# A change to a kernel

A Trainium2 kernel in raw Bass. Each change is traced through the code before it is run; then its result is given, and at the end why.

## The inputs

The reference program's inputs, by name, type and shape:

~~~text
L0_attn_query: float32 [1, 1024, 256]
L0_attn_kv_k: float32 [32, 128, 256]
L0_attn_kv_v: float32 [32, 128, 256]
L0_attn_Wq: float32 [256, 256]
L0_attn_Wo: float32 [256, 256]
L0_ffn_router_w: float32 [8, 256]
L0_ffn_w1: float32 [8, 256, 64]
L0_ffn_w2: float32 [8, 64, 256]
L0_ffn_w3: float32 [8, 256, 64]
L0_c: float32 [1, 256]
L0_wmod: float32 [256, 1536]
L1_attn_key: float32 [2, 256, 256]
L1_attn_value: float32 [2, 256, 256]
L1_attn_Wqkv: float32 [768, 256]
L1_attn_Wproj: float32 [256, 256]
L1_attn_bproj: float32 [256]
L1_ffn_ln1_w: float32 [256]
L1_ffn_ln2_w: float32 [256]
L1_ffn_wq: float32 [256, 2048]
L1_ffn_wk: float32 [256, 2048]
L1_ffn_wv: float32 [256, 2048]
L1_ffn_wo: float32 [2048, 256]
L1_ffn_gate_w: float32 [16, 256]
L1_ffn_eg_w: float32 [16, 176, 256]
L1_ffn_eu_w: float32 [16, 176, 256]
L1_ffn_ed_w: float32 [16, 256, 176]
L1_ffn_sg_w: float32 [352, 256]
L1_ffn_su_w: float32 [352, 256]
L1_ffn_sd_w: float32 [256, 352]
L1_c: float32 [1, 256]
L1_wmod: float32 [256, 1536]
~~~

## The kernel

This version passes the check below. Parts that the changes do not touch are left out, as marked.

~~~python
from contextlib import ExitStack
import numpy as np
import concourse.bass as bass
from concourse import mybir
F32 = mybir.dt.float32
BF16 = mybir.dt.bfloat16
F32R = mybir.dt.float32r
ALU = mybir.AluOpType
ACT = mybir.ActivationFunctionType
AX = mybir.AxisListType
P = 128
T = 1024
# ... lines 13 to 33 left out
    def sb(self, name, shape, dt=F32):
        return self.ctx.enter_context(self.nc.sbuf_tensor(f"{self.tag}_{name}", shape, dt))
    def sem(self, name):
        self.sems.append(self.nc.alloc_semaphore(name=f"{self.tag}_{name}"))
        return self.sems[-1]
# ... lines 39 to 49 left out
class Merge:
    PARTS = ((0, 8, 0), (8, DIRECT[0], 1))
    PIECES = ((0, 8), (8, 12), (12, DIRECT[0]))
    STEPS = 20
    PAIRS = 12
    def __init__(self, room, psum, ident, o_dram, den_dram, o_stored, o_full, o_out, s1_free, chunks, o, w_dram, gate, x, bias_dram=None):
        self.psum, self.ident, self.o_dram, self.den_dram, self.w_dram = psum, ident, o_dram, den_dram, w_dram
        self.o_stored, self.o_full, self.o_out, self.s1_free, self.chunks = o_stored, o_full, o_out, s1_free, chunks
        self.o, self.gate, self.x, self.bias_dram = o, gate, x, bias_dram
        sb, sem = room.sb, room.sem
# ... lines 60 to 73 left out
        self.w_clear, self.w_loaded, self.w_gated, self.sel_ready = sem("w_clear"), sem("w_loaded"), sem("w_gated"), sem("sel_ready")
# ... lines 75 to 77 left out
    def rows(self, n):
        lo, hi, c = self.PARTS[n]
        return slice(0, HD * (hi - lo))
    def den_rows(self, n):
        lo, hi, c = self.PARTS[n]
        return slice(0, 8 * (hi - lo))
    def place(self, lo, hi):
        n = 0 if lo < self.PARTS[0][1] else 1
        first = self.PARTS[n][0]
# ... lines 87 to 90 left out
        for lo, hi in self.PIECES + ((DIRECT[0], H),):
# ... lines 92 to 95 left out
    def store(self, sp, u):
        h, half = u // 2, u % 2
        lo, hi = next(piece for piece in self.PIECES if piece[0] <= h < piece[1])
# ... lines 99 to 104 left out
    def store_reciprocals(self, sp, n):
        lo, hi, c = self.PARTS[n]
# ... lines 107 to 112 left out
        for lo, hi in self.PIECES:
# ... lines 114 to 116 left out
    def load_den(self, sp, lo, hi):
# ... lines 118 to 120 left out
        by_row = self.piece_dram(lo, hi).rearrange("(g r) h (c n) -> r (h c) g n", r=32, n=P)
# ... lines 122 to 128 left out
    def add_den(self, pool, n):
        rows = self.den_rows(n)
        pool.wait_ge(self.den_loaded[n], 16 * (1 + n))
        for g in (1, 2, 3):
            if g > 1:
                pool.wait_ge(self.den_steps[n], g - 1)
            first = self.den4[rows, n, 0, :] if g == 1 else self.den[rows, n, :]
            pool.tensor_tensor(self.den[rows, n, :], first, self.den4[rows, n, g, :], ALU.add).then_inc(self.den_steps[n], 1)
        pool.wait_ge(self.den_steps[n], 3)
    def add_sums(self, pool, n, strips):
        rows, c = self.rows(n), self.PARTS[n][2]
        pool.wait_ge(self.sums_loaded[n], 64 * (1 + n))
        for g in strips:
            if g > 1:
                pool.wait_ge(self.sum_steps[n], g - 1)
            first = self.o4[rows, c, 0, :] if g == 1 else self.o[rows, c, :]
# ... lines 145 to 168 left out
    def select(self, dve):
        by_strip = self.ident[:, :].rearrange("p (g r) -> p r g", r=32)
        for n in range(2):
            dve.tensor_reduce(self.w_direct[:, n, D:D + 1], by_strip[:, HD:HD + 1, :], AX.X, ALU.add).then_inc(self.sel_ready, 1)
# ... lines 173 to 180 left out
    def add_out(self, dve, k):
        bank = k % 4
# ... lines 183 to 185 left out
        if self.is_pair(k):
            i = k - self.PAIRS
            dve.wait_ge(self.out_free, 8 + 2 * i + 2 if i < 2 else 2 * i + 2)
            dve.tensor_tensor(self.x[:, 2 * i:2 * i + 2, :], self.x[:, 2 * i:2 * i + 2, :],
                              self.psum[:, bank, :].rearrange("p (a n) -> p a n", n=D), ALU.add).then_inc(self.out_free, 1)
            return
        t = self.tile_of(k)
        dve.reciprocal(self.rec_token[:, k:k + 1], self.psum[:, bank, D:D + 1]).then_inc(self.token_ready, 1)
# ... lines 194 to 196 left out
        dve.scalar_tensor_tensor(self.x[:, t, :], self.psum[:, bank, 0:D], self.rec_token[:, k:k + 1], self.x[:, t, :],
                                 ALU.mult, ALU.add).then_inc(self.out_free, 1)
    def product(self, pe, k):
        bank = k % 4
        if k == 0:
            pe.wait_ge(self.s1_free, self.chunks)
            pe.wait_ge(self.w_gated, 2)
            pe.wait_ge(self.sel_ready, 2)
        if k >= 4:
            pe.wait_ge(self.out_free, k - 3)
        if self.is_pair(k):
            i = k - self.PAIRS
            if i == 0:
                for ready in self.o_ready:
                    pe.wait_ge(ready, 1)
            deep = self.rows(1)
            for a in range(2):
                token, out = slice((2 * i + a) * P, (2 * i + a + 1) * P), self.psum[:, bank, a * D:(a + 1) * D]
                pe.matmul(out, self.o[:, 0, token], self.w[:, 0, :], start=(a == 0), stop=False)
                mm = pe.matmul(out, self.o[deep, 1, token], self.w[deep, 1, :], start=False, stop=(a == 1))
            mm.then_inc(self.out_full, 1)
            return
        t, n = self.tile_of(k), int(k >= 8)
        pe.wait_ge(self.o_full, 2 * DIRECT[n] + t // 4 + 1)
        pe.matmul(self.psum[:, bank, 0:D + 1], self.o_out[:, 2 * n + t // 4, (t % 4) * P:(t % 4 + 1) * P], self.w_direct[:, n, :],
                  start=True, stop=True).then_inc(self.out_full, 1)
class Attention:
    def __init__(self, nc, ctx, psum, ident, ident_bf, tag, nkt, nb, o_dram, k_dram=None, v_dram=None, v_sb=None):
        self.nc, self.psum, self.ident, self.ident_bf, self.nkt, self.nb = nc, psum, ident, ident_bf, nkt, nb
# ... lines 226 to 239 left out
        sb, sem = room.sb, room.sem
# ... lines 241 to 243 left out
        self.k_rows = sb("k_rows", [P, nb, self.per_strip], F32R)
        self.q_rows = sb("q_rows", [P, nb, T], F32R)
# ... lines 246 to 249 left out
        self.zeros = sb("zeros", [P, nkt * HD], F32)
        self.one = sb("one", [P, 1], F32)
# ... lines 252 to 256 left out
        self.k_set = sem("k_set")
        self.k_loaded = sem("k_loaded")
        self.k_high = sem("k_high")
        self.k_split = sem("k_split")
        self.q_loaded = [sem(f"q_loaded{b}") for b in range(nb)]
        self.v_loaded = sem("v_loaded")
        self.v_ready = sem("v_ready")
        self.zeros_ready = sem("zeros_ready")
        self.table_loaded = sem("table_loaded")
# ... lines 266 to 273 left out
        self.q_set = sem("q_set")
# ... lines 275 to 299 left out
    def load_k(self, sp, h):
        keys = self.k_dram[HD * h:HD * h + HD, :]
        for n in range(2):
            part = keys[:, n * self.per_strip:(n + 1) * self.per_strip]
            at = STRIP * n
            for row in range(0, MROW, HD):
                sp.dma_start(self.k_in[at + row:at + row + HD, :], part).then_inc(self.k_loaded, 16)
    def load_v(self, sp, h):
        sp.dma_start(self.v_in[:, :], self.v_dram[h, :, :]).then_inc(self.v_loaded, 16)
    def split_keys(self, pool, h):
        b = h % self.nb
        pool.wait_ge(self.k_loaded, 96 * (h + 1))
        pool.tensor_tensor(self.k_rows[:, b, :], self.k_in[:, :], self.zeros[:, 0:1].broadcast_to([P, self.per_strip]),
                           ALU.add).then_inc(self.k_high, 1)
# ... lines 314 to 319 left out
    def copy_v(self, pool, h):
        b = h % self.nb
        if self.v_sb is None:
# ... lines 323 to 326 left out
        if h >= self.nb:
# ... lines 328 to 335 stand in the diff
        pool.memset(self.v_ext[:, :, :, HD:HD + 1], 1.0).then_inc(self.v_const, 1)
    def first_keys(self, pool):
        pool.memset(self.k_in[:, :], 1.0).then_inc(self.k_set, 1)
# ... lines 339 to 353 stand in the diff
        raw = self.v_sb is None
        first_heads = min(nb, 3)
        in_slots = sum(len(self.steps_after(u, g)) for u in range(us) for g in range(groups))
        def heads_split(u):
            return min(H, self.early + u + 1, nb + u // 2)
# ... lines 359 to 369 stand in the diff
            got = first_heads
            if raw:
# ... lines 372 to 378 left out
            sent = self.early + 1 if raw else H
            for u in range(2 * DIRECT[0]):
                sp.wait_ge(self.o_full, u + 1)
                merge.store(sp, u)
# ... lines 383 to 389 stand in the diff
                    self.load_k(sp, sent)
# ... lines 391 to 412 left out
            if front is not None:
                sp.wait_ge(front.extra_loaded, 16)
        @block.gpsimd
        def _(pool):
            def split_max(u):
# ... lines 418 to 425 left out
                pool.tensor_tensor(bf[:, :, :, MROW], neg, zero, ALU.add).then_inc(self.max_steps, 1)
# ... lines 427 to 429 left out
                pool.tensor_tensor(bf[:, :, :, MROW + 1], rest, zero, ALU.add).then_inc(self.max_steps, 1)
# ... lines 431 to 433 left out
            pool.wait_ge(self.zeros_ready, 1)
# ... lines 435 to 443 left out
            else:
                split_max(0)
                pool.wait_ge(projection.v_taken, TT)
# ... lines 447 to 476 left out
        def _(pe):
            def first_wait(n):
# ... lines 479 to 481 left out
                if c == 0 and u % 2 == 0:
                    h = u // 2
                    pe.wait_ge(self.q_loaded[h % nb], 16 * q_loads * (h // nb + 1))
# ... lines 485 to 504 left out
            def turn_maxima(u):
                b, half, bank = (u // 2) % nb, u % 2, self.bank_of(self.turn_at)
# ... lines 507 to 536 left out
            def slot(u, g):
                j = group * g
                one = u * steps + 2 * g + ahead
# ... lines 540 to 542 left out
                if one < self.chunks:
                    first_wait(one)
                    first_half(one, 1)
                    first_half(one, 0).then_inc(self.s1_full, 1)
# ... lines 547 to 557 left out
                for k in steps_here[:1]:
                    merge.product(pe, k)
# ... lines 560 to 563 left out
                elif u > 0:
                    pv_group(u - 1, groups - 1)
# ... lines 566 to 577 stand in the diff
            if front is not None:
                front.banks_free(pe)
# ... lines 580 to 584 left out
            for k in range(in_slots, merge.STEPS):
                merge.product(pe, k)
        @block.vector
        def _(dve):
# ... lines 589 to 605 left out
            dve.tensor_copy(self.ident_r[:, :], self.ident[:, :]).then_inc(self.turn_const, 1)
# ... lines 607 to 629 left out
        def _(act):
            def put_row(u):
# ... lines 632 to 646 stand in the diff
            act.wait_ge(self.table_loaded, 1)
            put_row(0)
            for u in range(us):
                for j in range(nkt):
# ... lines 651 to 656 left out
                    act.activation(self.probs[:, p % self.pring, :], psum[:, self.bank_of(self.filling(j)), :],
                                   ACT.Exp).then_inc(self.exp_done, 1)
LN_EPS = 1e-5
RMS_EPS = 1e-6
class Front:
# ... lines 662 to 665 left out
    def __init__(self, room, psum, space, ident, ident_bf, mod_col, mod_row, gates, x, h_t, wq):
        self.psum, self.ident, self.ident_bf, self.mod_col, self.mod_row, self.gates = psum, ident, ident_bf, mod_col, mod_row, gates
        self.x, self.h_t, self.wq = x, h_t, wq
        space = space[:, :, :, :].rearrange("p c g t -> p (c g t)")
        self.wmod = space[:, 0:24 * D].rearrange("p (l c n) -> p l c n", l=2, c=DC)
        self.xn = space[:, 24 * D:(24 + TT) * D].rearrange("p (t n) -> p t n", n=D)
        sb, sem = room.sb, room.sem
        self.c = sb("c", [P, 2 * DC])
        self.c_exp = sb("c_exp", [P, 2 * DC])
# ... lines 675 to 680 stand in the diff
        self.var = sb("var", [P, TT])
        self.rstd = sb("rstd", [P, TT])
# ... lines 683 to 685 left out
        self.w_loaded = [sem(f"w_loaded{i}") for i in range(3)]
        self.exp_ready, self.silu_steps, self.ones_ready, self.wide_ready = (sem(n) for n in ("exp_ready", "silu_steps", "ones_ready", "wide_ready"))
# ... lines 688 to 695 left out
    def register(self, block, attention, c_dram, wmod_dram, ident_dram, x_dram, extra_dram, extra, wq_dram):
        first = 2 * D
        @block.sync
        def _(sp):
# ... lines 700 to 713 stand in the diff
        @block.gpsimd
        def _(pool):
# ... lines 716 to 727 stand in the diff
                    pe.wait_ge(self.even_ready, t // 2 + 1)
                else:
                    pe.wait_ge(self.odd_ready, t // 2 + 1)
                for c in range(DC):
                    mm = pe.transpose(self.psum[:, 2 * c + t // 4, (t % 4) * P:(t % 4 + 1) * P],
                                      self.xn[:, t, c * P:(c + 1) * P], self.ident[:, :])
# ... lines 734 to 737 left out
        def _(dve):
            done = [0]
            def step(ins, n=1):
# ... lines 741 to 746 stand in the diff
            dve.wait_ge(self.silu_steps, 1)
            dve.reciprocal(self.c_exp[:, :], self.c_exp[:, :]).then_inc(self.silu_steps, 1)
# ... lines 749 to 760 left out
            dve.tensor_scalar(self.var[:, :], self.mv[:, :, 1], LN_EPS, None, ALU.add).then_inc(self.var_ready, 1)
            dve.wait_ge(self.cols_full, 1)
            dve.tensor_copy(self.mod_col[:, 0:2], self.psum[:, self.COL_BANK, 0:2]).then_inc(self.cols_taken, 1)
            dve.tensor_scalar(self.mod_col[:, 2:4], self.psum[:, self.COL_BANK, 2:4], 1.0, None, ALU.add).then_inc(self.cols_taken, 1)
# ... lines 765 to 771 left out
        @block.scalar
        def _(act):
# ... lines 774 to 780 stand in the diff
                act.activation(self.c_wide[:, i, :], self.ones[:, :], ACT.Identity, scale=self.c_silu[:, i:i + 1]).then_inc(self.wide_ready, 1)
            act.wait_ge(self.id_loaded, 16)
            act.activation(self.ident_bf[:, :], self.ident[:, :], ACT.Copy).then_inc(self.id_cast, 1)
# ... lines 784 to 811 left out
    def later_products(self, pe, n):
# ... lines 813 to 818 left out
        layer = (self.COLS if kind == "col" else self.ROWS)[i][0]
        pe.wait_ge(self.w_loaded[1 + layer], 16)
# ... lines 821 to 826 stand in the diff
        act.wait_ge(self.later_full, 1)
# ... lines 828 to 835 left out
    def make_gates(self, pool, spare):
# ... lines 837 to 841 left out
        pool.tensor_scalar(spare[:, :], spare[:, :], -1.0, None, ALU.add).then_inc(self.gate_steps, 1)
# ... lines 843 to 849 left out
def load_all(eng, loads, loaded):
    for dst, src in loads:
        eng.dma_start(dst, src).then_inc(loaded, 16)
    if loads:
        eng.wait_ge(loaded, 16 * len(loads))
def keep_busy(pe, psum, ident_bf, n):
    for _ in range(n):
        pe.matmul(psum[:, 7, 0:P], ident_bf[:, :], ident_bf[:, :], start=True, stop=True)
def normalise(nc, psum, tag, x, ident, rms, scale_col, bias_col, h_t, h_bf=None, scale_row=None, bias_row=None,
              h_nat=None, loads=(), busy=None):
    two = scale_row is not None
    with ExitStack() as ctx:
# ... lines 862 to 873 left out
        block = r.block()
# ... lines 875 to 878 left out
        def _(dve):
# ... lines 880 to 884 left out
            def statistics(src, rms, eps, nth):
# ... lines 886 to 897 left out
                dve.tensor_scalar(var[:, :], v, eps, None, ALU.add).then_inc(var_ready, 1)
# ... lines 899 to 906 left out
            if two:
# ... lines 908 to 912 left out
                for t in range(TT):
                    dve.wait_ge(steps, done[0] - TT + t + 1)
                    dve.scalar_tensor_tensor(h_nat[:, t, :], xs[:, t, :], rstd[:, t:t + 1], bias_row, ALU.mult,
                                             ALU.add).then_inc(steps, 1)
# ... lines 917 to 940 left out
        def _(act):
# ... lines 942 to 944 left out
            for i in range(2):
                act.wait_ge(turned, 4 * i + 4)
                for c in range(DC):
                    act.activation(h_t[:, c, i * 512:(i + 1) * 512], psum[:, 2 * c + i, :], ACT.Identity,
                                   scale=scale_col[:, c:c + 1],
                                   bias=bias_col[:, c:c + 1] if bias_col is not None else 0.0).then_inc(taken, 1)
            act.wait_ge(taken, 4)
class Projection:
    def __init__(self, room, psum, h_t, w, names, highs, lows, v_sb=None):
        self.psum, self.h_t, self.w, self.names, self.highs, self.lows, self.v_sb = psum, h_t, w, names, highs, lows, v_sb
        sem = room.sem
        self.full, self.high_done, self.low_done = sem("full"), sem("high_done"), sem("low_done")
        self.v_full, self.v_taken = (sem("v_full"), sem("v_taken")) if v_sb is not None else (None, None)
        self.pieces = [(i, c, half) for c in range(DC) for i in range(len(highs)) for half in range(2)]
# ... lines 959 to 964 stand in the diff
                pe.wait_ge(self.low_done, n - 3)
            if front is not None:
                front.tokens_ready(pe, half)
# ... lines 968 to 971 left out
    def value_products(self, pe, t):
        if t >= 4:
            pe.wait_ge(self.v_taken, t - 3)
        else:
            pe.wait_ge(self.low_done, len(self.pieces) - 3 + t)
        for k in range(DC):
            mm = pe.matmul(self.psum[:, 4 + t % 4, 0:D], self.h_t[:, k, t * P:(t + 1) * P], self.w[:, k, self.names - 1, :],
                           start=(k == 0), stop=(k == DC - 1))
        mm.then_inc(self.v_full, 1)
    def banks_free(self, pe):
        if self.v_sb is not None:
# ... lines 983 to 991 stand in the diff
    def values(self, act):
        for t in range(self.tiles):
# ... lines 994 to 996 left out
    def low_parts(self, dve):
        for n, (i, c, half) in enumerate(self.pieces):
            cut = slice(half * 512, (half + 1) * 512)
            dve.wait_ge(self.high_done, n + 1)
            dve.scalar_tensor_tensor(self.lows[i][:, c, cut], self.psum[:, 4 + n % 4, :], 0.25 if i == 0 else 1.0, self.highs[i][:, c, cut],
                                     ALU.mult, ALU.subtract).then_inc(self.low_done, 1)
def route(nc, psum, tag, h_t, w, ident, ident_bf, n_exp, top, n_rows, cw_dram=None, cw_sb=None):
    with ExitStack() as ctx:
# ... lines 1005 to 1014 left out
        block = r.block()
# ... lines 1016 to 1035 left out
        def _(act):
            act.wait_ge(less_ready, 1)
            act.activation(e[:, :, :], s[:, :, :], ACT.Exp).then_inc(exp_ready, 1)
# ... lines 1039 to 1072 left out
def experts_low(nc, psum, h_bf, w_in, w2_in, cw_t, ident, ident_bf, gate, x):
    ff, hid = 64, 512
    mt = hid // P
    with ExitStack() as ctx:
# ... lines 1077 to 1088 left out
        add = r.sb("add", [P, 2, 2 * D])
# ... lines 1090 to 1093 left out
        block = r.block()
# ... lines 1095 to 1181 left out
def add_gated(dve, psum, bank, y_full, add, add_done, gate, x, x_done):
    for i in range(TT // 2):
# ... lines 1184 to 1190 left out
        dve.tensor_tensor(x[:, 2 * i:2 * i + 2, :], x[:, 2 * i:2 * i + 2, :],
                          add[:, i % 2, :].rearrange("p (a n) -> p a n", n=D), ALU.add).then_inc(x_done, 1)
    dve.wait_ge(x_done, TT // 2)
FH, FD = 16, 128
EXPERTS, TOP, HIDDEN = 16, 6, 176
# ... lines 1196 to 1198 left out
PARTS = [(0, 0), (0, 1), (1, 0)]
FF_SCALE = 1.0 / float(np.sqrt(np.float32(FD)))
def wide_attention(nc, psum, t_t, qk_in, wv_in, wo_in, qk_dram, wv_dram, wo_dram, mask_dram, ident, x2):
# ... lines 1202 to 1206 left out
    slots = TT
# ... lines 1208 to 1210 left out
    with ExitStack() as ctx:
# ... lines 1212 to 1216 left out
        q_t = r.sb("q_t", [P, 2, 2, T], F32R)
        k_t = r.sb("k_t", [P, 2, 2, T], F32R)
        v = r.sb("v", [P, 2, TT, 2, FD], F32R)
        probs = r.sb("probs", [P, 2, T])
# ... lines 1221 to 1235 stand in the diff
        turned, pt_hi, pt_lo = r.sem("turned"), r.sem("pt_hi"), r.sem("pt_lo")
        av_full, ao_hi, ao_lo = r.sem("av_full"), r.sem("ao_hi"), r.sem("ao_lo")
        rec_done, wo_full, wo_taken = r.sem("rec_done"), r.sem("wo_full"), r.sem("wo_taken")
        block = r.block()
        def bank_pair(i):
            return psum[:, 2 * (i % 2):2 * (i % 2) + 2, :].rearrange("p a n -> p (a n)")
        def walk(eng, slot):
            many = 4 * slots
# ... lines 1244 to 1277 left out
        def _(sp):
            sp.dma_start(mask[:, :], mask_dram).then_inc(mask_loaded, 16)
            def load(dst, src, loaded):
                sp.dma_start(dst[:, :], src).then_inc(loaded, 16)
# ... lines 1282 to 1296 left out
        def _(pool):
            def split(it, n, each, parts, par, src, size, loaded, hi, lo, used=None):
                if n >= 1:
                    pool.wait_ge(loaded, it * (16 * each) + 16 * n)
                if used:
                    pool.wait_ge(*used)
                pool.tensor_tensor(parts[:, par, 0, :], src[:, :], zero[:, :].broadcast_to([P, size]), ALU.add).then_inc(hi, 1)
                pool.wait_ge(hi, it * each + (n + 1))
                pool.tensor_tensor(parts[:, par, 1, :], src[:, :], parts[:, par, 0, :], ALU.subtract).then_inc(lo, 1)
# ... lines 1306 to 1328 left out
        def _(pe):
            def product(out, left, right, first, last):
                for n, (a, b) in enumerate(PARTS):
                    mm = pe.matmul(out, left(a), right(b), start=(first and n == 0), stop=(last and n == len(PARTS) - 1))
                return mm
            def project(it, count, what, h, part, bank=6):
# ... lines 1335 to 1344 left out
                if what == "v":
                    for n in range(2):
                        t = 2 * part + n
                        for k in range(DC):
                            mm = product(psum[:, bank, n * 2 * FD:(n + 1) * 2 * FD], lambda a: t_parts[:, a, k, t * P:(t + 1) * P],
                                         lambda b: wv[:, 0, b, k * 2 * FD:(k + 1) * 2 * FD], k == 0, k == DC - 1)
                mm.then_inc(proj_full, 1)
            def scores(it, h, i):
                par, n = h % 2, (i + 1) * P
                if 8 * h + i >= 2:
                    pe.wait_ge(exp_done, it * (2 * slots) + (slots * h + i - 1))
                if i == 0 or i == 4:
                    pe.wait_ge(proj_lo, it * pieces + max(pieces_to("q", h, i // 4), pieces_to("k", h, i // 4)))
# ... lines 1358 to 1365 stand in the diff
                    if h > 0 or i > 4 * part:
                        pe.wait_ge(pt_lo, it * (2 * turned_head) + (turned_to(h, i - 1, part) if i > 4 * part else turned_to(h - 1, slots - 1, part)))
                    for j in range(4 * part, min(4 * part + 4, i + 1)):
                        mm = pe.transpose(psum[:, 4 + part, (j % 4) * P:(j % 4 + 1) * P],
                                          probs[:, i % 2, j * P:(j + 1) * P], ident[:, :])
                    mm.then_inc(turned, 1)
            def times_v(it, h, half):
                par = h % 2
                if h > 0 or half > 0:
                    pe.wait_ge(wo_taken, it * (2 * slots) + (slots * h + 4 * half))
# ... lines 1376 to 1378 left out
                for j in range(n):
                    lo = max(0, (j - 4 * half) * P)
                    mm = product(psum[:, 7, lo:512], lambda a: v[:, a, j, par, :], lambda b: p_t[half][:, b, j, lo:512], j == 0, j == n - 1)
                mm.then_inc(av_full, 1)
            def times_wo(it, h, pair):
                par = h % 2
                if pair % 2 == 0:
                    pe.wait_ge(ao_lo, it * 4 + (2 * h + pair // 2 + 1))
                else:
                    pe.wait_ge(wo_taken, it * (2 * slots) + (slots * h + 2 * pair))
# ... lines 1389 to 1406 left out
            pe.wait_ge(t_lo, DC)
# ... lines 1408 to 1414 stand in the diff
                return v[:, part, 2 * at:2 * at + 2, :, :].rearrange("p t h n -> p (t h n)")
            return (q_t if what == "q" else k_t)[:, h % 2, part, at * 512:(at + 1) * 512]
        def turned_of(i, bank, part):
            return p_t[i // 4][:, part, 4 * bank:min(4 * bank + 4, i + 1), (i % 4) * P:(i % 4 + 1) * P]
        def turned_from(i, bank):
            n = min(4, i + 1 - 4 * bank)
            return psum[:, 4 + bank, 0:n * P].rearrange("p (j n) -> p j n", n=P)
        @block.scalar
        def _(act):
            def take_projection(it, count, what, h, at, bank=6):
# ... lines 1425 to 1427 left out
            def take_turned(it, h, i):
                for bank in range(turned_banks(i)):
                    act.wait_ge(turned, it * (2 * turned_head) + turned_to(h, i, bank))
                    act.activation(turned_of(i, bank, 0), turned_from(i, bank), ACT.Copy).then_inc(pt_hi, 1)
            def slot(it, p, n):
# ... lines 1433 to 1440 left out
                if tile:
                    h, i = tile
                    act.wait_ge(max_ready, it * (2 * slots) + (slots * h + i + 1))
# ... lines 1444 to 1453 left out
        def _(dve):
# ... lines 1455 to 1458 left out
            def add_wo(it, h, pair):
                par = h % 2
                dve.wait_ge(wo_full, it * slots + (4 * h + pair + 1))
                if pair % 2 == 0:
                    dve.wait_ge(rec_done, it * 4 + (2 * h + pair // 2 + 1))
                for n in range(2):
                    t = 2 * pair + n
                    dve.scalar_tensor_tensor(x2[:, t, :], psum[:, 7, n * D:(n + 1) * D], rec[:, par, t:t + 1],
                                             x2[:, t, :], ALU.mult, ALU.add).then_inc(wo_taken, 1)
            def invert(it, h, half):
                dve.wait_ge(exp_done, it * (2 * slots) + (slots * h + 4 * (half + 1)))
                cut = slice(4 * half, 4 * (half + 1))
                dve.reciprocal(rec[:, h % 2, cut], den[:, h % 2, cut]).then_inc(rec_done, 1)
            def take_turned(it, h, i):
                for bank in range(turned_banks(i)):
                    dve.wait_ge(pt_hi, it * (2 * turned_head) + turned_to(h, i, bank))
                    dve.tensor_tensor(turned_of(i, bank, 1), turned_from(i, bank), turned_of(i, bank, 0), ALU.subtract).then_inc(pt_lo, 1)
            def slot(it, p, n):
                tile, piece, past, use = tile_of(p - 1, n), piece_in(p - 1, n), tile_of(p - 3, n), bank7(p - 1, n)
# ... lines 1478 to 1483 stand in the diff
                    take_projection(it, *piece)
# ... lines 1485 to 1496 left out
                    dve.tensor_tensor(t_parts[:, 1, c, cut], t_t[:, c, cut], t_parts[:, 0, c, cut], ALU.subtract).then_inc(t_lo, 1)
# ... lines 1498 to 1505 stand in the diff
    n_pos = 2 * UT
# ... lines 1507 to 1509 left out
    with ExitStack() as ctx:
# ... lines 1511 to 1521 left out
        w_loaded = [r.sem(f"w_loaded{i}") for i in range(2)]
# ... lines 1523 to 1528 left out
        block = r.block()
# ... lines 1530 to 1538 left out
        def _(sp):
            for n in range(UT):
                par = n % 2
                if n >= 2:
                    sp.wait_ge(dn_lo, n - 1)
                if n >= 1:
                    sp.dma_start(gu_in[:, par, :], gu_dram[n]).then_inc(w_loaded[par], 16)
                    sp.dma_start(dn_in[:, par, :], down_dram[n]).then_inc(w_loaded[par], 16)
                if n >= 2:
                    sp.wait_ge(hid_done, 2 * n - 2)
                first = min(n * P // HIDDEN, EXPERTS + 1)
                cut = min((first + 1) * HIDDEN - n * P, P) if first < EXPERTS + 1 else P
                parts = [(0, cut, first), (cut, P, first + 1)] if cut < P else [(0, P // 2, first), (P // 2, P, first)]
                for lo, hi, e in parts:
                    sp.dma_start(cw[lo:hi, par, :], cw_dram[e:e + 1, :].broadcast_to([hi - lo, T])).then_inc(cw_loaded[par], 16)
# ... lines 1554 to 1559 left out
        def _(pe):
            def down(it, k):
                par, half = (k // 2) % 2, k % 2
# ... lines 1563 to 1570 left out
            def position(it, k):
                par, half = (k // 2) % 2, k % 2
# ... lines 1573 to 1600 left out
        def _(act):
            def split_gu(it, n):
                if n >= 1:
                    act.wait_ge(w_loaded[n % 2], it * 32 + 32 * ((n + 1) // 2))
# ... lines 1605 to 1634 left out
        def _(pool):
            def split(it, n):
                par = n % 2
                pool.wait_ge(gu_hi, it * 2 + (n + 1))
                pool.tensor_tensor(gu[:, par, 1, :], gu_in[:, par, :], gu[:, par, 0, :], ALU.subtract).then_inc(gu_lo, 1)
                pool.wait_ge(dn_hi, it * 2 + (n + 1))
                pool.tensor_tensor(dn[:, par, 1, :], dn_in[:, par, :], dn[:, par, 0, :], ALU.subtract).then_inc(dn_lo, 1)
# ... lines 1642 to 1647 left out
            pool.tensor_tensor(x[:, :, :], x[:, :, :], x2[:, :, :], ALU.add).then_inc(x2_added, 1)
        @block.vector
        def _(dve):
            def position(it, k):
                par, half = (k // 2) % 2, k % 2
                dve.wait_ge(silu_done, it * 4 + (k + 1))
                dve.tensor_tensor(prod[:, k % 2, :], silu[:, k % 2, :], psum[:, 2 * (k % 2) + 1, :], ALU.mult).then_inc(prod_done, 1)
                if half == 0:
                    dve.wait_ge(cw_loaded[par], it * 32 + 32 * (k // 4 + 1))
                dve.wait_ge(prod_done, it * 4 + (k + 1))
                dve.tensor_tensor(hid[:, k % 2, :], prod[:, k % 2, :], cw[:, par, half * 512:(half + 1) * 512], ALU.mult).then_inc(hid_done, 1)
# ... lines 1659 to 1667 left out
            for i in range(TT // 2):
# ... lines 1669 to 1673 left out
                dve.tensor_tensor(x[:, 2 * i:2 * i + 2, :], x[:, 2 * i:2 * i + 2, :], g, ALU.add).then_inc(x_done, 1)
def adaln_two_layers(nc, i, out):
    CLEARED.clear()
    with ExitStack() as ctx:
        def sb(name, shape, dt=F32):
            return ctx.enter_context(nc.sbuf_tensor(name, shape, dt))
        def scratch(name, shape, dt=F32):
            return nc.dram_tensor(name, shape, dt, kind="Internal").ap()
        psum = ctx.enter_context(nc.psum_tensor("psum", [P, 8, 512], F32))
        x = sb("x", [P, TT, D])
        h_t = sb("h_t", [P, DC, T])
        ident = sb("ident", [P, P])
        ident_bf = sb("ident_bf", [P, P], BF16)
# ... lines 1687 to 1698 left out
        with ExitStack() as part:
            with ExitStack() as core:
# ... lines 1701 to 1707 stand in the diff
                front = Front(attention.room, psum, merge.o4, ident, ident_bf, mod_col, mod_row, gates, x, h_t, wq[:, :, 0, :])
# ... lines 1709 to 1715 stand in the diff
            w_up = part.enter_context(nc.sbuf_tensor("w_up", [P, 2, DC, 512], F32))
            w_down = part.enter_context(nc.sbuf_tensor("w_down", [P, 4, D], F32))
            normalise(nc, psum, "n1", x, ident, False, mod_col[:, 6:8], mod_col[:, 4:6], h_t, h_bf,
                      loads=[(w_router[:, :, :], chunks(i["router0"])),
                             (w_up[:, 0, :, :], chunks(i["w1"])), (w_up[:, 1, :, :], chunks(i["w3"])),
                             (w_down[:, :, :], chunks(i["w2"]))], busy=ident_bf)
            cw_t = part.enter_context(nc.sbuf_tensor("cw_t0", [P, T], F32))
            route(nc, psum, "r0", h_t, w_router, ident, ident_bf, 8, 2, 8, cw_sb=cw_t)
            experts_low(nc, psum, h_bf, w_up, w_down, cw_t, ident, ident_bf, gates[:, 1, :], x)
        with ExitStack() as part:
            with ExitStack() as core:
                v_sb = core.enter_context(nc.sbuf_tensor("v_sb", [P, H, TT, HD], F32))
# ... lines 1728 to 1735 stand in the diff
                    wqkv = front.enter_context(nc.sbuf_tensor("wqkv", [P, DC, 3, D], F32))
                    normalise(nc, psum, "n2", x, ident, False, mod_col[:, 10:12], mod_col[:, 8:10], h_t,
                              loads=[(wqkv[:, :, :, :].rearrange("p c i n -> p c (i n)"), chunks(i["wqkv1"]))], busy=ident_bf)
# ... lines 1739 to 1745 stand in the diff
            wv_in = part.enter_context(nc.sbuf_tensor("wv_in", [P, 2 * DC * FD], F32))
            wo_in = part.enter_context(nc.sbuf_tensor("wo_in", [P, D], F32))
            normalise(nc, psum, "n3", x, ident, True, ln_w[:, 0:2], None, h_t, None, mod_row[:, 5, :], mod_row[:, 4, :], x2,
                      [(qk_in[:, :], i["wqk2"][0, :, :]), (wv_in[:, :], i["wv2"][0, :, :]), (wo_in[:, :], i["wo2"][0, :, :])], ident_bf)
            wide_attention(nc, psum, h_t, qk_in, wv_in, wo_in, i["wqk2"], i["wv2"], i["wo2"], i["mask"], ident, x2)
# ... lines 1751 to 1753 left out
            normalise(nc, psum, "n4", x2, ident, True, ln_w[:, 2:4], None, h_t,
                      loads=[(w_router[:, :, :], chunks(i["router1"])), (gu_in[:, 0, :], i["w_gu"][0]), (dn_in[:, 0, :], i["w_dn"][0])], busy=ident_bf)
# ... lines 1756 to 1803 left out
~~~

## The check

Each version is built for the chip and then run in the instruction-level simulator with its race detector on. The run must end, and the outputs must be finite and agree with the reference within bounds. A version can fail by a data race, a semaphore race, a deadlock, NaN or inf, wrong values, a read of memory that it has not written, or a refusal by the build. The simulator fills memory that was never written with NaN and refuses most reads of bytes that still belong to an earlier tile.

## Change 1, to the kernel above

~~~diff
--- before.py
+++ after.py
@@ -328,8 +328,9 @@
             pool.wait_ge(self.o_full, 2 * (h - self.nb + 1))
         z = self.zeros[:, :].rearrange("p (k d) -> p k d", d=HD)
         pool.tensor_tensor(self.v_ext[:, b, :, 0:HD], v, z, ALU.add).then_inc(self.v_ready, 1)
+    def clear_queries(self, pool):
+        pool.memset(self.q_rows[:, :, :].bitcast(F32), 0.0).then_inc(self.q_set, 1)
     def clear(self, pool):
-        pool.memset(self.q_rows[:, :, :].bitcast(F32), 0.0).then_inc(self.q_set, 1)
         pool.memset(self.max_bf[:, :, :, :, :], 0.0).then_inc(self.turn_const, 1)
         pool.memset(self.v_ext[:, :, :, :], 0.0).then_inc(self.v_const, 1)
         pool.wait_ge(self.v_const, 1)
@@ -339,15 +340,17 @@
         pool.wait_ge(self.k_set, 1)
         pool.memset(self.zeros[:, :], 0.0).then_inc(self.zeros_ready, 1)
         pool.wait_ge(self.zeros_ready, 1)
+        self.clear_queries(pool)
         self.clear(pool)
         self.split_keys(pool, 0)
     def prepare(self, block):
         @block.gpsimd
         def _(pool):
             pool.memset(self.zeros[:, :], 0.0).then_inc(self.zeros_ready, 1)
+            self.clear_queries(pool)
             pool.memset(self.k_rows[:, :, :].bitcast(F32), 1.0).then_inc(self.k_set, 1)
             self.clear(pool)
-    def run(self, block, load_q, q_loads, merge, projection, front=None):
+    def run(self, block, load_q, load_kr, q_loads, merge, projection, front=None):
         psum, nkt, nb, steps, groups, group, us = self.psum, self.nkt, self.nb, self.steps, self.groups, self.group, self.us
         q_rows, k_rows = self.q_rows, self.k_rows
         ahead = steps + self.shift
@@ -359,11 +362,15 @@
         @block.sync
         def _(sp):
             sp.wait_ge(self.q_set, 1)
-            if not raw:
-                sp.wait_ge(self.k_set, 1)
-            projection.chunk_done(sp, 0)
+            projection.queries_done(sp)
             for h in range(first_heads):
-                load_q(sp, (0,) if h == 0 else (0, 1), q_rows[:, h, :], k_rows[:, h, :], h, self.q_loaded[h])
+                strips = (0,) if h == 0 else (0, 1)
+                load_q(sp, strips, q_rows[:, h, :], h, self.q_loaded[h])
+                if not raw:
+                    if h == 0:
+                        sp.wait_ge(self.k_set, 1)
+                        projection.chunk_done(sp, 0)
+                    load_kr(sp, strips, k_rows[:, h, :], h, self.q_loaded[h])
                 if raw and h == 0:
                     sp.wait_ge(self.k_split, 2)
                     self.load_k(sp, 1)
@@ -383,7 +390,9 @@
                 if got < min(H, nb + (u + 1) // 2):
                     if got == 8:
                         projection.chunk_done(sp, 1)
-                    load_q(sp, (0, 1), q_rows[:, got % nb, :], k_rows[:, got % nb, :], got, self.q_loaded[got % nb])
+                    load_q(sp, (0, 1), q_rows[:, got % nb, :], got, self.q_loaded[got % nb])
+                    if not raw:
+                        load_kr(sp, (0, 1), k_rows[:, got % nb, :], got, self.q_loaded[got % nb])
                     got += 1
                 while sent < min(H, heads_split(u) + 1):
                     sp.wait_ge(self.k_split, 2 * sent)
@@ -566,12 +575,17 @@
                 for k in steps_here[1:]:
                     merge.product(pe, k)
             projection.products(pe, front)
+            if front is not None:
+                front.stay_busy(pe)
+            values_ahead = min(2, projection.tiles)
+            for t in range(values_ahead):
+                projection.value_products(pe, t)
             for n in range(ahead):
                 first_wait(n)
                 first_half(n, 0)
                 first_half(n, 1).then_inc(self.s1_full, 1)
-                if n < projection.tiles:
-                    projection.value_products(pe, n)
+                if n + values_ahead < projection.tiles:
+                    projection.value_products(pe, n + values_ahead)
                 if front is not None:
                     front.later_products(pe, n)
             projection.banks_free(pe)
@@ -632,15 +646,23 @@
                 act.wait_ge(self.turned, u + 1)
                 act.activation(self.q_max[0:QMAX_ROWS, u % 2, :], psum[0:QMAX_ROWS, self.bank_of(self.turn_at), :],
                                ACT.Copy).then_inc(self.row_ready, 1)
+            def load_table():
+                act.wait_ge(self.zeros_ready, 1)
+                act.activation(self.one[:, :], self.zeros[:, 0:1], ACT.Exp).then_inc(self.table_loaded, 1)
+            if not raw:
+                load_table()
+            projection.high_queries(act)
+            projection.queries_done(act)
             act.wait_ge(self.q_set, 1)
+            load_q(act, (1,), q_rows[:, 0, :], 0, self.q_loaded[0])
             if not raw:
+                projection.high_keys(act)
+                projection.chunk_done(act, 0)
                 act.wait_ge(self.k_set, 1)
-            act.wait_ge(self.zeros_ready, 1)
-            act.activation(self.one[:, :], self.zeros[:, 0:1], ACT.Exp).then_inc(self.table_loaded, 1)
-            projection.high_parts(act, 0)
-            projection.chunk_done(act, 0)
-            load_q(act, (1,), q_rows[:, 0, :], k_rows[:, 0, :], 0, self.q_loaded[0])
+                load_kr(act, (1,), k_rows[:, 0, :], 0, self.q_loaded[0])
             projection.high_parts(act, 1)
+            if raw:
+                load_table()
             projection.values(act)
             if front is not None:
                 front.take_later(act)
@@ -675,6 +697,7 @@
         self.c_silu = sb("c_silu", [P, 2 * DC])
         self.c_wide = sb("c_wide", [P, 2 * DC, P])
         self.ones = sb("ones", [P, P])
+        self.ones_bf = sb("ones_bf", [P, P], BF16)
         self.root = sb("root", [P, 1])
         self.stats = sb("stats", [P, TT, 6])
         self.mv = sb("mv", [P, TT, 2])
@@ -700,14 +723,15 @@
             by_row = [wmod_dram[n].rearrange("(c p) n -> p c n", p=P) for n in range(2)]
             x_tiles = x_dram.rearrange("(t p) d -> p t d", p=P)
             sp.dma_start(self.c[:, :], c_dram).then_inc(self.c_loaded, 16)
-            sp.dma_start(self.wmod[:, 0, :, 0:first], by_row[0][:, :, 0:first]).then_inc(self.w_loaded[0], 16)
             for n in range(2):
                 sp.dma_start(self.x[:, 4 * n:4 * n + 4, :], x_tiles[:, 4 * n:4 * n + 4, :]).then_inc(self.x_loaded[n], 16)
+            sp.dma_start(self.wmod[:, 0, :, 0:first], by_row[0][:, :, 0:first]).then_inc(self.w_loaded[0], 16)
             sp.dma_start(self.ident[:, :], ident_dram).then_inc(self.id_loaded, 16)
             sp.wait_ge(attention.k_set, 1)
             attention.load_k(sp, 0)
             sp.dma_start(self.wq, wq_dram).then_inc(self.wq_loaded, 16)
             attention.load_v(sp, 0)
+            sp.wait_ge(attention.k_loaded, 96)
             sp.dma_start(self.wmod[:, 0, :, first:6 * D], by_row[0][:, :, first:6 * D]).then_inc(self.w_loaded[1], 16)
             sp.dma_start(self.wmod[:, 1, :, :], by_row[1]).then_inc(self.w_loaded[2], 16)
             sp.dma_start(extra, extra_dram).then_inc(self.extra_loaded, 16)
@@ -716,12 +740,15 @@
             attention.first_keys(pool)
         @block.tensor
         def _(pe):
+            pe.wait_ge(self.ones_ready, 1)
+            keep_busy(pe, self.psum, self.ones_bf, 90)
             pe.wait_ge(self.silu_steps, 3)
             pe.wait_ge(self.w_loaded[0], 16)
             for i in range(2):
                 for c in range(DC):
                     mm = self.col_product(pe, i, c)
             mm.then_inc(self.cols_full, 1)
+            keep_busy(pe, self.psum, self.ones_bf, 20)
             pe.wait_ge(self.id_loaded, 16)
             for t in range(TT):
                 if t % 2 == 0:
@@ -741,6 +768,7 @@
                 done[0] += n
                 ins.then_inc(self.steps, 1)
                 dve.wait_ge(self.steps, done[0])
+            dve.memset(self.ones_bf[:, :], 1.0).then_inc(self.ones_ready, 1)
             dve.memset(self.ones[:, :], 1.0).then_inc(self.ones_ready, 1)
             dve.wait_ge(self.exp_ready, 1)
             dve.tensor_scalar(self.c_exp[:, :], self.c_exp[:, :], 1.0, None, ALU.add).then_inc(self.silu_steps, 1)
@@ -774,7 +802,7 @@
             act.wait_ge(self.c_loaded, 16)
             act.activation(self.c_exp[:, :], self.c[:, :], ACT.Exp, scale=-1.0).then_inc(self.exp_ready, 1)
             act.wait_ge(self.exp_ready, 1)
-            act.wait_ge(self.ones_ready, 1)
+            act.wait_ge(self.ones_ready, 2)
             act.activation(self.root[:, :], self.ones[:, 0:1], ACT.Sqrt).then_inc(self.root_table, 1)
             act.wait_ge(self.silu_steps, 3)
             for i in range(2 * DC):
@@ -821,6 +849,8 @@
         mm = self.col_product(pe, i, c) if kind == "col" else self.row_product(pe, i)
         if at == len(self.groups) - 1:
             mm.then_inc(self.later_full, 1)
+    def stay_busy(self, pe):
+        keep_busy(pe, self.psum, self.ones_bf, 25)
     def banks_free(self, pe):
         pe.wait_ge(self.later_taken, 8)
     def take_later(self, act):
@@ -959,6 +989,8 @@
         self.tiles = TT if v_sb is not None else 0
     def chunk_done(self, eng, c):
         eng.wait_ge(self.low_done, len(self.pieces) // DC * (c + 1))
+    def queries_done(self, eng):
+        eng.wait_ge(self.low_done, 2)
     def products(self, pe, front=None):
         for n, (i, c, half) in enumerate(self.pieces):
             if n >= 4:
@@ -983,9 +1015,13 @@
             pe.wait_ge(self.v_taken, TT)
         else:
             pe.wait_ge(self.low_done, len(self.pieces))
-    def high_parts(self, act, c):
+    def high_queries(self, act):
+        self.high_parts(act, 0, (0,))
+    def high_keys(self, act):
+        self.high_parts(act, 0, (1,))
+    def high_parts(self, act, c, which=(0, 1)):
         for n, (i, chunk, half) in enumerate(self.pieces):
-            if chunk == c:
+            if chunk == c and i in which:
                 act.wait_ge(self.full, n + 1)
                 act.activation(self.highs[i][:, c, half * 512:(half + 1) * 512], self.psum[:, 4 + n % 4, :], ACT.Copy,
                                scale=0.25 if i == 0 else 1.0).then_inc(self.high_done, 1)
@@ -1221,15 +1257,13 @@
         p_t = [r.sb(f"p_t{half}", [P, 2, 4 * (half + 1), 512], F32R) for half in range(2)]
         ao = r.sb("ao", [P, 2, 512], F32R)
         mask = r.sb("mask", [P, P])
-        mask_bf = r.sb("mask_bf", [P, P], BF16)
-        id_bf = r.sb("id_bf", [P, P], BF16)
         zero = r.sb("zero", [P, 1])
         neg_max = r.sb("neg_max", [P, TT])
         den = r.sb("den", [P, 2, TT])
         rec = r.sb("rec", [P, 2, TT])
         qk_loaded, wv_loaded, wo_loaded = r.sem("qk_loaded"), r.sem("wv_loaded"), r.sem("wo_loaded")
         zero_set, qk_hi, qk_lo, wv_hi, wv_lo, wo_hi, wo_lo = (r.sem(n) for n in ("zero_set", "qk_hi", "qk_lo", "wv_hi", "wv_lo", "wo_hi", "wo_lo"))
-        mask_loaded, const_ready = r.sem("mask_loaded"), r.sem("const_ready")
+        mask_loaded, masked = r.sem("mask_loaded"), r.sem("masked")
         t_hi, t_lo = r.sem("t_hi"), r.sem("t_lo")
         proj_full, proj_hi, proj_lo = r.sem("proj_full"), r.sem("proj_hi"), r.sem("proj_lo")
         sc_full, max_ready, exp_done = r.sem("sc_full"), r.sem("max_ready"), r.sem("exp_done")
@@ -1358,8 +1392,8 @@
                 s = bank_pair(i)
                 for lo in range(0, n, 512):
                     hi = min(lo + 512, n)
-                    product(s[:, lo:hi], lambda a: q_t[:, par, a, i * P:(i + 1) * P], lambda b: k_t[:, par, b, lo:hi], True, hi < n)
-                pe.matmul(s[:, i * P:n], id_bf[:, :], mask_bf[:, :], start=False, stop=True).then_inc(sc_full, 1)
+                    mm = product(s[:, lo:hi], lambda a: q_t[:, par, a, i * P:(i + 1) * P], lambda b: k_t[:, par, b, lo:hi], True, True)
+                mm.then_inc(sc_full, 1)
             def turn(it, h, i):
                 pe.wait_ge(exp_done, it * (2 * slots) + (slots * h + i + 1))
                 for part in range(turned_banks(i)):
@@ -1408,7 +1442,6 @@
             for n, what in enumerate("qk"):
                 project(0, n, what, 0, 0, 6 + n)
             pe.wait_ge(t_lo, 2 * DC)
-            pe.wait_ge(const_ready, 2)
             walk(pe, slot)
         def piece_of(what, h, at, part):
             if what == "v":
@@ -1478,6 +1511,9 @@
                 if tile:
                     h, i = tile
                     dve.wait_ge(sc_full, it * (2 * slots) + (slots * h + i + 1))
+                    last = bank_pair(i)[:, i * P:(i + 1) * P]
+                    dve.tensor_tensor(last, last, mask[:, :], ALU.add).then_inc(masked, 1)
+                    dve.wait_ge(masked, it * (2 * slots) + (slots * h + i + 1))
                     dve.tensor_reduce(neg_max[:, i:i + 1], bank_pair(i)[:, 0:(i + 1) * P], AX.X, ALU.max,
                                       negate=True).then_inc(max_ready, 1)
                 if piece:
@@ -1498,8 +1534,6 @@
             for n, what in enumerate("qk"):
                 take_projection(0, n, what, 0, 0, 6 + n)
             dve.wait_ge(mask_loaded, 16)
-            dve.tensor_copy(mask_bf[:, :], mask[:, :]).then_inc(const_ready, 1)
-            dve.tensor_copy(id_bf[:, :], ident[:, :]).then_inc(const_ready, 1)
             walk(dve, slot)
             dve.wait_ge(wo_taken, FH * slots)
 def experts_high(nc, psum, t_t, gu_in, dn_in, gu_dram, down_dram, cw_dram, ident, x2, gate, x, out_dram):
@@ -1701,7 +1735,7 @@
                 attention = Attention(nc, core, psum, ident, ident_bf, "a0", nk0 // P, 3, o0, i["k0"], i["v0"])
                 q_high = core.enter_context(nc.sbuf_tensor("q_high", [P, DC, T], F32R))
                 q_low = core.enter_context(nc.sbuf_tensor("q_low", [P, DC, T], F32R))
-                def load_q(eng, strips, q_rows, k_rows, h, loaded):
+                def load_q(eng, strips, q_rows, h, loaded):
                     send_rows(eng, strips, q_rows, (q_high, q_low, q_high), h, None, loaded)
                 merge = attention.merging(den0, h_t, i["wo0"], gates[:, 0, :], x)
                 wq = core.enter_context(nc.sbuf_tensor("wq", [P, DC, 1, D], F32))
@@ -1709,7 +1743,7 @@
                 projection = Projection(attention.room, psum, h_t, wq, 1, (q_high,), (q_low,))
                 with nc.Block() as block:
                     front.register(block, attention, i["c"], i["wmod"], i["ident"], i["x"], i["ln_w"], ln_w[:, :], chunks(i["wq0"]))
-                    attention.run(block, load_q, 6, merge, projection, front)
+                    attention.run(block, load_q, None, 6, merge, projection, front)
         with ExitStack() as part:
             h_bf = part.enter_context(nc.sbuf_tensor("h_bf", [P, DC, T], BF16))
             w_router = part.enter_context(nc.sbuf_tensor("w_router0", [P, DC, 8], F32))
@@ -1728,8 +1762,9 @@
                 attention = Attention(nc, core, psum, ident, ident_bf, "a1", T // P, 4, o1, v_sb=v_sb)
                 q_high, q_low, k_high, k_low = (core.enter_context(nc.sbuf_tensor(f"{n}1", [P, DC, T], F32R))
                                                 for n in ("q_high", "q_low", "k_high", "k_low"))
-                def load_q(eng, strips, q_rows, k_rows, h, loaded):
+                def load_q(eng, strips, q_rows, h, loaded):
                     send_rows(eng, strips, q_rows, (q_high, q_low, q_high), h, None, loaded)
+                def load_kr(eng, strips, k_rows, h, loaded):
                     send_rows(eng, strips, k_rows, (k_high, k_high, k_low), h, T // 2, loaded)
                 merge = attention.merging(den1, h_t, i["wproj1"], gates[:, 2, :], x, i["bproj"])
                 with ExitStack() as front:
@@ -1739,7 +1774,7 @@
                     projection = Projection(attention.room, psum, h_t, wqkv, 3, (q_high, k_high), (q_low, k_low), v_sb)
                     with nc.Block() as block:
                         attention.prepare(block)
-                        attention.run(block, load_q, 12, merge, projection)
+                        attention.run(block, load_q, load_kr, 12, merge, projection)
         with ExitStack() as part:
             x2 = part.enter_context(nc.sbuf_tensor("x2", [P, TT, D], F32))
             qk_in = part.enter_context(nc.sbuf_tensor("qk_in", [P, 2 * DC * FD], F32))
~~~

### Trace

1. Hunks in order.
- `clear_queries` is split out of `clear` (`q_rows`, `q_set`), and both callers call it first.
- `run` gains `load_kr`. SP waits `queries_done` and loads q rows, then key rows.
- The PE order becomes: `products`, then `stay_busy`, then two `value_products`, then the first halves.
- ACT: the table load, high parts, waits and strip-1 loads are reordered.
- Front gains `ones_bf` [128,128] bf16 (256 bytes). Its SP queue is reordered and gains a `k_loaded` wait.
- Front PE gains `keep_busy` 90 and 20 (bank 7, columns 0:128). DVE gains a memset on `ones_ready`, and ACT now waits for 2.
- `stay_busy` adds 25 products to bank 7. Projection gains `queries_done`, `high_queries`, `high_keys`.
- wide_attention: `mask_bf`, `id_bf` and `const_ready` go. The mask is now added by DVE in PSUM, with `masked`.
- The q and k row loaders become two closures.

2. `clear_queries`. In `first_keys` it runs after the `zeros_ready` wait, and in `prepare` right after the memset of `zeros`. `q_set` still gets exactly one increment, before any `load_q`, since SP and ACT both wait `q_set` 1. That part is in order.

3. Front's SP queue. Does `sp.wait_ge(attention.k_loaded, 96)` ever fill? `load_k(sp, 0)` runs two strips. The existing `split_keys` wait is `96 * (h + 1)`, so one head gives six DMAs of 16, which is 96. They are issued before the wait, and `k_set` comes from Pool without any need of SP. The wait ends. Moving `w_loaded[0]` behind the x loads only delays it.

4. `ones_ready`. DVE issues memset of `ones_bf` (to 1) and then of `ones` (to 2). PE waits 1 and reads `ones_bf`; ACT waits 2 and reads `ones`. VectorE is a strict FIFO, so count 1 is the `ones_bf` memset. The operands of the added matmul are bf16 in SBUF on both sides, 128 by 128, with the output in PSUM: legal.

5. Front's `keep_busy(pe, self.psum, self.ones_bf, 90)` writes `psum[:, 7, 0:P]` before the column products. It is PE work ahead of PE work, and nothing has yet been put into bank 7 by the printed lines.
The 20 after `mm.then_inc(self.cols_full, 1)` are more delicate: DVE at that time reads `self.psum[:, self.COL_BANK, 0:2]` and `2:4`. `COL_BANK` is defined in a left-out line. If it is 7 this collides; the printed lines do not decide it. The token transposes use banks `2 * c + t // 4`, that is 0 to 3, so they are apart.

6. `stay_busy`. Who last used bank 7 when it begins? In the first block the projection is `Projection(attention.room, psum, h_t, wq, 1, (q_high,), (q_low,))`. DC is 2: `wmod` takes 24*D as l=2, c=DC, and each layer row has 6*D. `pieces` is c in 0,1, i in 0, half in 0,1, which is four pieces:
- n=0: c 0, half 0, bank 4
- n=1: c 0, half 1, bank 5
- n=2: c 1, half 0, bank 6
- n=3: c 1, half 1, bank 7

The readers use the same formula: ACT `act.wait_ge(self.full, n + 1)` then `self.psum[:, 4 + n % 4, :]`, and DVE `dve.wait_ge(self.high_done, n + 1)` then `self.psum[:, 4 + n % 4, :]`. So piece 3 is read by ACT after `full` 4 and by DVE after `high_done` 4, over all 512 columns of bank 7.

7. What holds PE between piece 3 and `stay_busy`? `products` waits `low_done` only for `n >= 4`, which never happens with four pieces. `front.tokens_ready` comes before the matmuls of a piece. Lines 968 to 971 are left out; they must hold the matmuls with the increment of `full`, which ACT waits for. Then `run` does `if front is not None: front.stay_busy(pe)`, whose body is only `keep_busy(pe, self.psum, self.ones_bf, 25)`, and `keep_busy` contains no wait. Both `psum` names are the one tensor of `adaln_two_layers`.
So PE issues the first dummy product, start=True, into bank 7 columns 0:128 directly after piece 3, while ACT can only begin its copy once `full` reaches 4. No semaphore orders the dummy write after ACT's read or DVE's read. The PSUM page of the Trainium skill says that a TensorE write against a ScalarE or VectorE access in one bank and quadrant must be guarded. In addition the dummy product puts 128.0 in those columns, so q_high and q_low of tokens 512 to 639 can be lost.

8. Could a wait of earlier order cover it? ACT reaches piece 3 after `queries_done(act)`, `q_set` and `load_q`, which makes it later rather than earlier. Before the change, the next PE work was `first_wait(0)`, which waits on `q_loaded`. Now 25 products come ahead of that. The suspicion stands.

9. The value products ahead. With `v_sb` there are eight pieces. `value_products(0)` waits `low_done` 5 and bank 4 was last used by n=4; t=1 waits 6, for bank 5. ACT reaches `high_parts(act, 1)` after `chunk_done(act, 0)` = `low_done` 4, which needs only `high_done` 4, from `high_queries` and `high_keys`. No cycle. In the first block `tiles` is 0, so `values_ahead` is 0.

10. `queries_done` is `low_done` 2: pieces 0 and 1 are i=0, c=0 in both blocks. Heads 0 to 3 at most are loaded before `chunk_done`, and later SP loads at `got == 8` keep `chunk_done(sp, 1)`. In the first block `load_kr` is None, but each call stands under `not raw`. The table load for raw now stands before `values`, still ahead of `act.wait_ge(self.table_loaded, 1)`.

11. wide_attention. `last` is a 128-column PSUM slice, and `mask` is SBUF: one PSUM tensor input, fp32 output, legal. `sc_full` precedes the add, `masked` reaches it*16 + 8*h + i + 1 before the reduce, and ACT waits `max_ready`. `mask_loaded` is waited before `walk`. Each 512 part now ends with stop=True and the last `mm` increments `sc_full`; matmuls complete in order. This holds.

12. Weighing. Step 7 is met on every schedule early in the first block: an unordered PE write to bank 7 against ACT's and DVE's reads of piece 3. The uncertain `COL_BANK` case would be the same kind. Wrong values would follow from the same place, but the race detector should speak first. The forecast is a data race in PSUM bank 7.

Verdict before the run: it fails with a data race (chance of passing: 4 in 100).

### Result

The version failed with a data race.

~~~text
PsumBankConflict: PSUM bank conflict (core 0): Activation READ(psum) and the earlier PE WRITE(psum) both use PSUM bank 7, partitions 0-31, and nothing orders them: the earlier instruction is PE instruction #167 and engine Activation is only synchronized with PE instructions through #142.
Prior Instruction I-1203 :  PE Matmult out=[dt.float32@psum_set+3584:[[4096, 128], [1, 128]]] in=[dt.bfloat16@a0_ones_bf_set:[[128, 128], [1, 128]], dt.bfloat16@a0_ones_bf_set:[[128, 128], [1, 128]]] start_tensor_calc=True stop_tensor_calc=True tile_size=(128, 128) tile_position=(0, 0) 
Current Instruction I-7853 : ACT Activation wait:S[a0_full]>=4 out=[dt.float32r@q_high_set+1536:[[2048, 128], [1, 512]]] in=[dt.float32@psum_set+3584:[[4096, 128], [1, 512]], 0, 0.25, 0] func=ActivationFunctionType.Copy  update:S[a0_high_done]++1
~~~

## Trying a fix

Step 7 found this fault. The PE Matmult on `a0_ones_bf` is the last of `stay_busy`'s 25: piece 3 ends at PE #142, and 142 + 25 = #167. The Activation waiting for `a0_full` >= 4 is `high_parts` reading piece 3 from bank 7.

~~~diff
--- before.py
+++ after.py
@@ -577,4 +577,5 @@
             projection.products(pe, front)
             if front is not None:
+                projection.banks_free(pe)
                 front.stay_busy(pe)
             values_ahead = min(2, projection.tiles)
~~~

In the first block `v_sb` is None, so `banks_free` waits for `low_done` 4. DVE reaches it only after `high_done` 4, so both reads of bank 7 are over before the dummy products. ACT and DVE need only the pieces already issued, plus `low_done` 2 and `q_set`, so no cycle is visible. The 20 earlier products likely spare `COL_BANK`, since no conflict was reported there. Left-out DVE lines and a later fault, masking or second block, remain the risk. Chance of passing: 86 in 100.

The patched version passed the check.

The pass confirms that the wait for `low_done` 4 clears the race and makes no deadlock in the simulator; the patched version was not run on a chip. It cures the fault and keeps the 25 products, but gives up their overlap with the last reads, and the first score matmuls now queue behind it too. By the printed lines, dummies aimed at bank 4 behind `low_done` 1 would give up less; that version was not run. The remark on `COL_BANK` guessed at a left-out line.

## Why change 1 failed

The rule comes from the message and from the PSUM page of the Trainium skill: two engines on one bank and quadrant need a semaphore between them, and being next in PE order supplies none against ACT or DVE. Before the change no dummy product stood between the projection and the first scores.

On a chip (not run) the page gives `PSUM_COLLISION` and wrong reads, and 128.0 may replace projection values.

The trace in hindsight. Steps 6 and 7 decided it, and both hold. Step 10 is false in "Heads 0 to 3 at most are loaded before `chunk_done`": with separate key rows only head 0's query rows precede `chunk_done(sp, 0)`, the first loop covers heads 0 to 2, and heads 0 to 7 precede `chunk_done(sp, 1)`. Step 5 left `COL_BANK` open, on a left-out line; the patched version keeps the 20 products on bank 7, and the simulator finds no conflict there. Steps 9 and 11 named no fault, and the pass agrees in the simulator. Step 7 inferred the hidden matmuls of lines 968 to 971; #142 bears that out.

To carry over. When dummy matmuls are added to keep TensorE busy, list which engines still have to read the bank they write, and find the PE wait that follows those reads; being next in PE order does not protect another engine's reads.
